# Two transformer layers with attention, expert feed-forward blocks and layer normalisation

A Trainium2 kernel in Tile, and a series of changes to it. Each change is traced through the code, then its result is given.

The kernel keeps four batches of activations in the SBUF tiles `X` and runs four stages over them: causal attention, attention with gated experts, attention with a relative bias, and an expert-choice feed-forward block. In `head`, TensorE writes scores into a `ps` tile, ScalarE takes the exponential into `pr`, `transpose_tiles` turns `pr` into `prT` through `pt` tiles, and TensorE accumulates the result in `po`, which VectorE scales into `z`. Operands of the next pair are prepared before the heads of the current pair, from two-buffer tags of `work` and, in the stage with a relative bias, from two alternating sets of `rows` and `cols` tiles. PSUM holds three pools: `ps` tiles of two banks each, and `pt` and `po` tiles of one bank each. The framework derives every semaphore from the tile accesses, and a tile that reuses a slot waits for the accesses of the tile that held it.

## The inputs

The reference program's inputs, by name, type and shape:

~~~text
L0_attn_x: float32 [4, 1024, 128]
L0_attn_W_Q: float32 [16, 64, 128]
L0_attn_W_K: float32 [16, 64, 128]
L0_attn_W_V: float32 [16, 64, 128]
L0_attn_W_O: float32 [16, 128, 64]
L0_ffn_Wq: float32 [128, 2560]
L0_ffn_Wkv: float32 [128, 5120]
L0_ffn_Ws: float32 [128, 40]
L0_ffn_Wd: float32 [128, 40]
L0_ffn_Wo: float32 [64, 640]
L1_attn_Wq: float32 [128, 1024]
L1_attn_Wk: float32 [128, 1024]
L1_attn_Wv: float32 [128, 1024]
L1_attn_Wo: float32 [1024, 128]
L1_attn_rel_bias: float32 [32, 16]
L1_ffn_Wg: float32 [128, 16]
L1_ffn_bg: float32 [16]
L1_ffn_w1: float32 [16, 128, 128]
L1_ffn_b1: float32 [16, 1]
L1_ffn_w2: float32 [16, 128, 128]
L1_ffn_b2: float32 [16, 1]
L1_ffn_w3: float32 [16, 128, 128]
L1_ffn_b3: float32 [16, 1]
~~~

## The kernel

This version passes the check below.

~~~python
from contextlib import ExitStack
import concourse.bass as bass
import concourse.tile as tile
from concourse import mybir
from concourse.masks import make_causal_mask, make_identity
from concourse._compat import with_exitstack
F32 = mybir.dt.float32
AF = mybir.ActivationFunctionType
ALU = mybir.AluOpType
AX = mybir.AxisListType
P = 128
B = 4
S = 1024
D = 128
NT = S // P
H = 16
NPAIR = H // 2
DH = 64
HF = 8
E5 = 5
TOPH = 3
NE = 16
TOPK = 32
EPS = 1e-5
NEG = -1e10
@with_exitstack
def blocks_kernel(
    ctx: ExitStack,
    tc: tile.TileContext,
    x_in: bass.AP,
    a0_wq: bass.AP,
    a0_wk: bass.AP,
    a0_wv: bass.AP,
    a0_wo: bass.AP,
    f0_wq: bass.AP,
    f0_wkv: bass.AP,
    f0_ws: bass.AP,
    f0_wd: bass.AP,
    f0_wo: bass.AP,
    a1_wq: bass.AP,
    a1_wk: bass.AP,
    a1_wv: bass.AP,
    a1_wo: bass.AP,
    rel_bias: bass.AP,
    wg: bass.AP,
    bg: bass.AP,
    w1: bass.AP,
    b1: bass.AP,
    w2: bass.AP,
    b2: bass.AP,
    w3: bass.AP,
    b3: bass.AP,
    c_bucket: bass.AP,
    c_blocks: bass.AP,
    c_far: bass.AP,
    out: bass.AP,
):
    nc = tc.nc
    const = ctx.enter_context(tc.tile_pool(name="const", bufs=1))
    wA = ctx.enter_context(tc.tile_pool(name="wA", bufs=1))
    work = ctx.enter_context(tc.tile_pool(name="work", bufs=2))
    small = ctx.enter_context(tc.tile_pool(name="small", bufs=4))
    dram = ctx.enter_context(tc.tile_pool(name="dram", bufs=1, space=bass.MemoryType.DRAM))
    ps_s = ctx.enter_context(tc.tile_pool(name="ps_s", bufs=2, space=bass.MemoryType.PSUM))
    ps_t = ctx.enter_context(tc.tile_pool(name="ps_t", bufs=2, space=bass.MemoryType.PSUM))
    ps_o = ctx.enter_context(tc.tile_pool(name="ps_o", bufs=2, space=bass.MemoryType.PSUM))
    X = []
    for b in range(B):
        xb = const.tile([P, NT, D], F32, name=f"x{b}", tag=f"x{b}")
        X.append(xb)
    def load_x(b):
        nc.sync.dma_start(X[b], x_in[b].rearrange("(t p) d -> p t d", p=P))
    def load_attn(wq, wk, wv, wo, n):
        ws = []
        for w, tag in ((wq, "wq"), (wk, "wk"), (wv, "wv")):
            t = wA.tile([P, H * DH], F32, name=f"{tag}{n}", tag=tag)
            nc.sync.dma_start(t, w)
            ws.append(t)
        t = wA.tile([P, NPAIR, D], F32, name=f"wo{n}", tag="wo")
        nc.sync.dma_start(t, wo.rearrange("(c p) e -> p c e", p=P))
        return (*ws, t)
    load_x(0)
    attn0 = load_attn(a0_wq, a0_wk, a0_wv, a0_wo, 0)
    for b in range(1, B):
        load_x(b)
    ident = const.tile([P, P], F32, name="ident")
    make_identity(nc, ident)
    mask = const.tile([P, P], F32, name="mask")
    make_causal_mask(nc, mask, NEG)
    flip = [0]
    def evac(dst, src):
        flip[0] ^= 1
        if flip[0]:
            nc.vector.tensor_copy(dst, src)
        else:
            nc.scalar.copy(dst, src)
    def transpose_tiles(dst, src, n):
        for g in range(0, n, 4):
            m = min(4, n - g)
            pt = ps_t.tile([P, 512], F32, name="pt", tag="pt")
            for t in range(m):
                nc.tensor.transpose(pt[:, t * P : (t + 1) * P], src(g + t), ident)
            evac(dst[:, g * P : (g + m) * P], pt[:, : m * P])
    def x_transposed(b):
        xT = work.tile([P, S], F32, name="xT", tag="xT")
        transpose_tiles(xT, lambda t: X[b][:, t, :], NT)
        return xT
    def layernorm(b):
        st = small.tile([P, NT, 6], F32, name="st", tag="st")
        mv = small.tile([P, NT, 2], F32, name="mv", tag="mv")
        for t in range(NT):
            nc.vector.bn_stats(st[:, t, :], X[b][:, t, :])
            nc.vector.bn_aggr(mv[:, t, :], st[:, t, :])
        rs = small.tile([P, NT], F32, name="rs", tag="rs")
        nc.vector.tensor_scalar_add(rs, mv[:, :, 1], EPS)
        nc.scalar.activation(rs, rs, AF.Sqrt)
        nc.vector.reciprocal(rs, rs)
        for t in range(NT):
            nc.vector.tensor_scalar(
                X[b][:, t, :], X[b][:, t, :], mv[:, t, 0:1], rs[:, t : t + 1],
                ALU.subtract, ALU.mult,
            )
    def projected(w, lo, xT):
        ps = ps_s.tile([P, S], F32, name="ps", tag="ps")
        for c in range(0, S, 512):
            nc.tensor.matmul(
                ps[:, c : c + 512], w[:, lo : lo + P], xT[:, c : c + 512], start=True, stop=True
            )
        return ps
    def values(w, lo, xT):
        v = work.tile([P, NT, P], F32, name="v", tag="v")
        ps = ps_s.tile([P, S], F32, name="ps", tag="ps")
        for t in range(NT):
            nc.tensor.matmul(
                ps[:, t * P : (t + 1) * P], xT[:, t * P : (t + 1) * P], w[:, lo : lo + P],
                start=True, stop=True,
            )
        evac(v[:, : NT // 2, :], ps[:, : S // 2].rearrange("p (t c) -> p t c", c=P))
        evac(v[:, NT // 2 :, :], ps[:, S // 2 :].rearrange("p (t c) -> p t c", c=P))
        return v
    def head(rT, cT, v, z, bias=None, causal=False):
        sums = small.tile([P, NT], F32, name="sums", tag="sums")
        po = ps_o.tile([P, NT, DH], F32, name="po", tag="po")
        for i in range(NT):
            n = i + 1 if causal else NT
            w = n * P
            ps = ps_s.tile([P, S], F32, name="ps", tag="ps")
            for c in range(0, w, 512):
                e = min(w, c + 512)
                nc.tensor.matmul(
                    ps[:, c:e], rT[:, i * P : (i + 1) * P], cT[:, c:e], start=True, stop=True
                )
            if causal:
                dg = ps[:, i * P : w]
                nc.vector.tensor_tensor(dg, dg, mask, ALU.add)
            if bias is not None:
                lo, hi = max(0, i - 1), min(NT, i + 2)
                near = ps[:, lo * P : hi * P]
                nc.vector.tensor_tensor(
                    near, near, bias[:, (lo - i + 1) * P : (hi - i + 1) * P], ALU.add
                )
            nmax = small.tile([P, 1], F32, name="nmax", tag="nmax")
            nc.vector.tensor_reduce(nmax, ps[:, :w], AX.X, ALU.max, negate=True)
            pr = work.tile([P, S], F32, name="pr", tag="pr", bufs=3)
            nc.scalar.activation(
                pr[:, :w], ps[:, :w], AF.Exp, bias=nmax, accum_out=sums[:, i : i + 1]
            )
            prT = work.tile([P, S], F32, name="prT", tag="prT", bufs=3)
            transpose_tiles(prT, lambda t: pr[:, t * P : (t + 1) * P], n)
            for t in range(n):
                nc.tensor.matmul(
                    po[:, i, :], prT[:, t * P : (t + 1) * P], v(t),
                    start=(t == 0), stop=(t == n - 1),
                )
        rec = small.tile([P, NT], F32, name="rec", tag="rec")
        nc.vector.reciprocal(rec, sums)
        nc.vector.tensor_tensor(
            z, po, rec.unsqueeze(2).to_broadcast([P, NT, DH]), ALU.mult
        )
    def add_to_x(b, ps):
        nc.vector.tensor_tensor(
            X[b], X[b], ps.rearrange("p (t d) -> p t d", d=D), ALU.add
        )
    def project_out(b, pair, z, wo):
        zT = work.tile([P, S], F32, name="zT", tag="zT")
        transpose_tiles(zT, lambda t: z[:, t, :], NT)
        ps = ps_s.tile([P, S], F32, name="ps", tag="ps")
        for t in range(NT):
            nc.tensor.matmul(
                ps[:, t * D : (t + 1) * D], zT[:, t * P : (t + 1) * P], wo[:, pair, :],
                start=True, stop=True,
            )
        add_to_x(b, ps)
    wF_stack = ExitStack()
    wF = wF_stack.enter_context(tc.tile_pool(name="wF", bufs=1))
    gq = wF.tile([P, HF * E5 * DH], F32, name="gq")
    gkv = wF.tile([P, 2 * HF * E5 * DH], F32, name="gkv")
    gsd = wF.tile([P, 2 * HF * E5], F32, name="gsd")
    go = wF.tile([P, 3, D], F32, name="go")
    nc.sync.dma_start(gq, f0_wq)
    nc.sync.dma_start(gkv, f0_wkv)
    nc.sync.dma_start(gsd[:, : HF * E5], f0_ws)
    nc.sync.dma_start(gsd[:, HF * E5 :], f0_wd)
    nc.sync.dma_start(go[:, 0:2, :], f0_wo[: 2 * P].rearrange("(c p) m -> p c m", p=P))
    nc.sync.dma_start(go[:DH, 2, :], f0_wo[2 * P :])
    rb = small.tile([2 * H, H], F32, name="rb", tag="rb", bufs=1)
    nc.scalar.dma_start(rb, rel_bias)
    oh = work.tile([2 * H, 512], F32, name="oh", tag="rT")
    nc.scalar.dma_start(oh, c_bucket)
    pb = ps_t.tile([P, 512], F32, name="pb", tag="pt")
    nc.tensor.matmul(pb[:H, :], rb, oh, start=True, stop=True)
    tb = work.tile([H, 512], F32, name="tb", tag="cT")
    nc.vector.tensor_copy(tb, pb[:H, :])
    tb_d = dram.tile([H, P, 512], F32, name="tb_d")
    nc.scalar.dma_start(tb_d, tb.unsqueeze(1).to_broadcast([H, P, 512]))
    shifted = tb_d[:, :, :]
    wq, wk, wv, wo = attn0
    for b in range(B):
        xT = x_transposed(b)
        def prepare0(pair):
            ps = projected(wk, pair * P, xT)
            rT = work.tile([P, S], F32, name="rT", tag="rT")
            nc.scalar.mul(rT, ps, DH**-0.5)
            ps = projected(wq, pair * P, xT)
            cT = work.tile([P, S], F32, name="cT", tag="cT")
            nc.vector.tensor_copy(cT, ps)
            return rT, cT, values(wv, pair * P, xT)
        ready = prepare0(0)
        for pair in range(NPAIR):
            rT, cT, v = ready
            if pair + 1 < NPAIR:
                ready = prepare0(pair + 1)
            z = work.tile([P, NT, P], F32, name="z", tag="z")
            for j in range(2):
                f = slice(j * DH, (j + 1) * DH)
                head(rT[f, :], cT[f, :], lambda t: v[:, t, f], z[:, :, f], causal=True)
            project_out(b, pair, z, wo)
        layernorm(b)
    attn1 = load_attn(a1_wq, a1_wk, a1_wv, a1_wo, 1)
    NG = NT * 2 * HF
    GS = 2 * HF * E5
    with tc.tile_pool(name="s2", bufs=1) as s2:
        for b in range(B):
            xT = x_transposed(b)
            ps = ps_s.tile([P, S], F32, name="ps", tag="ps")
            for t in range(NT):
                nc.tensor.matmul(
                    ps[:, t * P : t * P + GS], xT[:, t * P : (t + 1) * P], gsd, start=True, stop=True
                )
            sg = s2.tile([P, NT, GS], F32, name="sg", tag="sg")
            nc.scalar.activation(
                sg, ps.rearrange("p (t c) -> p t c", c=P)[:, :, :GS], AF.Sigmoid
            )
            sg5 = sg.rearrange("p t (g e) -> p (t g) e", e=E5)
            lose = s2.tile([P, NG, E5], F32, name="lose", tag="lose")
            nc.gpsimd.memset(lose, 0.0)
            for j in range(E5):
                for lo, hi, op in ((0, j, ALU.is_gt), (j + 1, E5, ALU.is_ge)):
                    if lo == hi:
                        continue
                    cmp = s2.tile([P, NG, E5], F32, name="cmp", tag="cmp")
                    nc.vector.tensor_tensor(
                        cmp[:, :, lo:hi],
                        sg5[:, :, j : j + 1].to_broadcast([P, NG, hi - lo]),
                        sg5[:, :, lo:hi],
                        op,
                    )
                    nc.vector.tensor_tensor(
                        lose[:, :, lo:hi], lose[:, :, lo:hi], cmp[:, :, lo:hi], ALU.add
                    )
            md = s2.tile([P, NT, GS], F32, name="md", tag="md")
            nc.vector.tensor_scalar(
                md.rearrange("p t c -> p (t c)"), lose.rearrange("p g e -> p (g e)"),
                float(TOPH), None, ALU.is_lt,
            )
            gate = s2.tile([P, NT, GS], F32, name="gate", tag="gate")
            nc.gpsimd.tensor_tensor(gate, sg, md, ALU.mult)
            G = s2.tile([P, NT, E5, DH], F32, name="G", tag="G")
            NC2 = 2 * E5 * DH
            def mixed(w, lo, gates, dst, t, engine):
                ps = ps_s.tile([P, S], F32, name="ps", tag="ps")
                for c, e in ((0, 512), (512, NC2)):
                    nc.tensor.matmul(
                        ps[:, c:e], xT[:, t * P : (t + 1) * P], w[:, lo + c : lo + e],
                        start=True, stop=True,
                    )
                tmp = s2.tile([P, 2, E5, DH], F32, name="tmp", tag="tmp", bufs=3)
                nc.vector.tensor_tensor(
                    tmp.rearrange("p h e d -> p (h e) d"),
                    ps[:, :NC2].rearrange("p (g d) -> p g d", d=DH),
                    gates.unsqueeze(2).to_broadcast([P, 2 * E5, DH]),
                    ALU.mult,
                )
                if engine is nc.vector:
                    nc.vector.tensor_reduce(
                        dst, tmp.rearrange("p h e d -> p h d e"), AX.X, ALU.add
                    )
                else:
                    nc.gpsimd.tensor_tensor(
                        tmp[:, :, 0:2, :], tmp[:, :, 0:2, :], tmp[:, :, 2:4, :], ALU.add
                    )
                    nc.gpsimd.tensor_tensor(
                        tmp[:, :, 0, :], tmp[:, :, 0, :], tmp[:, :, 1, :], ALU.add
                    )
                    nc.gpsimd.tensor_tensor(dst, tmp[:, :, 0, :], tmp[:, :, 4, :], ALU.add)
            def prepare1(pair):
                nq = s2.tile([P, NT, P], F32, name="nq", tag="nq")
                nk = s2.tile([P, NT, P], F32, name="nk", tag="nk")
                v = work.tile([P, NT, P], F32, name="v", tag="v")
                half = HF * E5
                for t in range(NT):
                    gs = gate[:, t, pair * 2 * E5 : (pair + 1) * 2 * E5]
                    gd = gate[:, t, half + pair * 2 * E5 : half + (pair + 1) * 2 * E5]
                    split = lambda a: a[:, t, :].rearrange("p (h d) -> p h d", d=DH)
                    mixed(gq, pair * NC2, gd, split(nq), t, nc.vector)
                    mixed(gkv, pair * NC2, gs, split(nk), t, nc.gpsimd)
                    mixed(gkv, half * DH + pair * NC2, gs, split(v), t, nc.gpsimd)
                rT = work.tile([P, S], F32, name="rT", tag="rT")
                for g in range(0, NT, 4):
                    pt = ps_t.tile([P, 512], F32, name="pt", tag="pt")
                    for t in range(4):
                        nc.tensor.transpose(pt[:, t * P : (t + 1) * P], nq[:, g + t, :], ident)
                    nc.scalar.mul(rT[:, g * P : (g + 4) * P], pt, DH**-0.5)
                cT = work.tile([P, S], F32, name="cT", tag="cT")
                transpose_tiles(cT, lambda t: nk[:, t, :], NT)
                return rT, cT, v
            ready = prepare1(0)
            for pair in range(HF // 2):
                rT, cT, v = ready
                if pair + 1 < HF // 2:
                    ready = prepare1(pair + 1)
                z = work.tile([P, NT, P], F32, name="z", tag="z")
                for j in range(2):
                    h = 2 * pair + j
                    f = slice(j * DH, (j + 1) * DH)
                    head(rT[f, :], cT[f, :], lambda t: v[:, t, f], z[:, :, f])
                    for g in range(0, NT, 2):
                        za = z[:, g : g + 2, f].unsqueeze(2).to_broadcast([P, 2, E5, DH])
                        ma = (
                            md[:, g : g + 2, HF * E5 + h * E5 : HF * E5 + (h + 1) * E5]
                            .unsqueeze(3)
                            .to_broadcast([P, 2, E5, DH])
                        )
                        if h == 0:
                            nc.gpsimd.tensor_tensor(G[:, g : g + 2], za, ma, ALU.mult)
                        else:
                            zm = s2.tile([P, 2, E5, DH], F32, name="zm", tag="zm", bufs=2)
                            nc.gpsimd.tensor_tensor(zm, za, ma, ALU.mult)
                            nc.gpsimd.tensor_tensor(
                                G[:, g : g + 2], G[:, g : g + 2], zm, ALU.add
                            )
            py = ps_s.tile([P, S], F32, name="py", tag="ps")
            for t in range(NT):
                gt = G[:, t].rearrange("p e d -> p (e d)")
                pt = ps_t.tile([P, 512], F32, name="pt", tag="pt")
                nc.tensor.transpose(pt[:, 0:P], gt[:, 0:P], ident)
                nc.tensor.transpose(pt[:, P : 2 * P], gt[:, P : 2 * P], ident)
                nc.tensor.transpose(pt[:DH, 2 * P : 3 * P], gt[:, 2 * P :], ident)
                GT = s2.tile([P, 3, P], F32, name="GT", tag="GT", bufs=2)
                evac(GT[:, 0:2, :], pt[:, : 2 * P].rearrange("p (c t) -> p c t", c=2))
                evac(GT[:DH, 2, :], pt[:DH, 2 * P : 3 * P])
                for c, k in ((0, P), (1, P), (2, DH)):
                    nc.tensor.matmul(
                        py[:, t * D : (t + 1) * D], GT[:k, c, :], go[:k, c, :],
                        start=(c == 0), stop=(c == 2),
                    )
            add_to_x(b, py)
            layernorm(b)
    wF_stack.close()
    wM = ctx.enter_context(tc.tile_pool(name="wM", bufs=1))
    experts = []
    for w, tag in ((w1, "w1"), (w2, "w2"), (w3, "w3")):
        t = wM.tile([P, NE, D], F32, name=tag, tag=tag)
        nc.sync.dma_start(t, w.rearrange("e d o -> d e o"))
        experts.append(t)
    wg32 = wM.tile([P, TOPK], F32, name="wg32")
    nc.gpsimd.memset(wg32, 0.0)
    nc.sync.dma_start(wg32[:, :NE], wg)
    bgc = wM.tile([TOPK, 1], F32, name="bgc")
    nc.gpsimd.memset(bgc, 0.0)
    nc.sync.dma_start(bgc[:NE, :], bg.unsqueeze(1))
    b1c = wM.tile([P, NE], F32, name="b1c")
    nc.sync.dma_start(b1c, b1.rearrange("e o -> (e o)").partition_broadcast(P))
    b2c = wM.tile([P, NE], F32, name="b2c")
    nc.sync.dma_start(b2c, b2.rearrange("e o -> (e o)").partition_broadcast(P))
    b3c = wM.tile([P, 4], F32, name="b3c")
    with nc.allow_non_contiguous_dma(reason="sixteen biases"):
        for q in range(4):
            nc.sync.dma_start(
                b3c[q * TOPK : (q + 1) * TOPK, :],
                b3.rearrange("(g q) o -> q (g o)", q=4)[q].partition_broadcast(TOPK),
            )
    slots = wM.tile([P, TOPK], F32, name="slots")
    nc.gpsimd.iota(
        slots, [[1, TOPK]], base=1, channel_multiplier=0, allow_small_or_imprecise_dtypes=True
    )
    lg = wM.tile([P, S], F32, name="lg")
    with tc.tile_pool(name="s3", bufs=1) as s3:
        near = s3.tile([P, H, 3 * P], F32, name="near")
        nc.sync.dma_start(
            near, bass.AP(shifted.tensor, shifted.offset + 127, [[511, P], [P * 512, H], [1, 3 * P]])
        )
        far = s3.tile([P, H, NT], F32, name="far")
        fr, cn, cp = slice(DH, DH + NT), None, None
        ends = s3.tile([P, 2, H], F32, name="ends")
        nc.sync.dma_start(ends[fr, 0, :], rel_bias[15].partition_broadcast(NT))
        nc.sync.dma_start(ends[fr, 1, :], rel_bias[31].partition_broadcast(NT))
        sides = s3.tile([P, 2, NT], F32, name="sides")
        nc.sync.dma_start(sides[fr], c_far)
        fpos = s3.tile([P, H, NT], F32, name="fpos")
        for side, dst in ((0, far), (1, fpos)):
            nc.gpsimd.tensor_tensor(
                dst[fr],
                ends[fr, side, :].unsqueeze(2).to_broadcast([NT, H, NT]),
                sides[fr, side, :].unsqueeze(1).to_broadcast([NT, H, NT]),
                ALU.mult,
            )
        nc.gpsimd.tensor_tensor(far[fr], far[fr], fpos[fr], ALU.add)
        K = DH + NT
        rows, cols = [], []
        for n in range(4):
            t = s3.tile([K, S], F32, name=f"row{n}", tag=f"row{n}")
            nc.sync.dma_start(t[fr, :], c_blocks)
            rows.append(t)
            cols.append(s3.tile([K, S], F32, name=f"col{n}", tag=f"col{n}"))
        wq, wk, wv, wo = attn1
        turn = [0]
        for b in range(B):
            xT = x_transposed(b)
            def prepare3(pair):
                k = turn[0] % 2
                turn[0] += 1
                ops = [(rows[2 * k + j], cols[2 * k + j]) for j in range(2)]
                ps = projected(wq, pair * P, xT)
                for j in range(2):
                    nc.scalar.mul(ops[j][0][:DH, :], ps[j * DH : (j + 1) * DH, :], H**-0.5)
                ps = projected(wk, pair * P, xT)
                for j in range(2):
                    evac(ops[j][1][:DH, :], ps[j * DH : (j + 1) * DH, :])
                    nc.gpsimd.tensor_copy(
                        ops[j][1][fr, :].rearrange("p (t c) -> p t c", c=P),
                        far[fr, 2 * pair + j, :].unsqueeze(2).to_broadcast([NT, NT, P]),
                    )
                return ops, values(wv, pair * P, xT)
            ready = prepare3(0)
            for pair in range(NPAIR):
                ops, v = ready
                if pair + 1 < NPAIR:
                    ready = prepare3(pair + 1)
                z = work.tile([P, NT, P], F32, name="z", tag="z")
                for j in range(2):
                    f = slice(j * DH, (j + 1) * DH)
                    head(
                        ops[j][0], ops[j][1], lambda t: v[:, t, f], z[:, :, f],
                        bias=near[:, 2 * pair + j, :],
                    )
                project_out(b, pair, z, wo)
            layernorm(b)
            xT = x_transposed(b)
            ps = ps_s.tile([P, S], F32, name="ps", tag="ps")
            for c in range(0, S, 512):
                nc.tensor.matmul(
                    ps[:TOPK, c : c + 512], wg32, xT[:, c : c + 512], start=True, stop=True
                )
            nc.vector.tensor_scalar(
                lg[b * TOPK : (b + 1) * TOPK, :], ps[:TOPK, :], bgc, None, ALU.add
            )
    s4 = ctx.enter_context(tc.tile_pool(name="s4", bufs=2))
    nmax = small.tile([P, 1], F32, name="nmax", tag="nmax")
    nc.vector.tensor_reduce(nmax, lg, AX.X, ALU.max, negate=True)
    probs = work.tile([P, S], F32, name="probs", tag="rT")
    tot = small.tile([P, 1], F32, name="tot", tag="tot")
    nc.scalar.activation(probs, lg, AF.Exp, bias=nmax, accum_out=tot)
    nc.vector.reciprocal(tot, tot)
    nc.vector.tensor_scalar_mul(probs, probs, tot)
    cur = probs
    for r in range(TOPK // 8):
        top8 = small.tile([P, 8], F32, name="top8", tag="top8")
        nc.vector.max(top8, cur)
        nxt = work.tile([P, S], F32, name="left", tag="cT")
        nc.vector.match_replace(nxt, top8, cur, -1.0)
        cur = nxt
    chosen = work.tile([P, S], F32, name="chosen", tag="v")
    nc.vector.tensor_scalar(chosen, cur, 0.0, None, ALU.is_lt)
    slot = work.tile([P, S], F32, name="slot", tag="z")
    nc.vector.tensor_tensor_scan(slot, chosen, chosen, 0.0, ALU.add, ALU.max)
    nc.vector.tensor_tensor(slot, slot, chosen, ALU.mult)
    slotT = work.tile([P, S], F32, name="slotT", tag="zT")
    transpose_tiles(slotT, lambda t: slot[:, t * P : (t + 1) * P], NT)
    probT = work.tile([P, S], F32, name="probT", tag="xT")
    transpose_tiles(probT, lambda t: probs[:, t * P : (t + 1) * P], NT)
    for b in range(B):
        back = s4.tile([P, 4, S], F32, name="back", tag="back")
        pg = ps_o.tile([P, 512], F32, name="pg", tag="po")
        for t in range(NT):
            at = slice(t * P + b * TOPK, t * P + b * TOPK + NE)
            pick = s4.tile([P, NE, TOPK], F32, name="pick", tag="pick", bufs=8)
            nc.vector.tensor_tensor(
                pick,
                slotT[:, at].unsqueeze(2).to_broadcast([P, NE, TOPK]),
                slots.unsqueeze(1).to_broadcast([P, NE, TOPK]),
                ALU.is_equal,
            )
            nc.tensor.matmul(
                pg, X[b][:, t, :], pick.rearrange("p e s -> p (e s)"),
                start=(t == 0), stop=(t == NT - 1),
            )
            nc.gpsimd.tensor_tensor(
                pick, pick, probT[:, at].unsqueeze(2).to_broadcast([P, NE, TOPK]), ALU.mult
            )
            pt = ps_t.tile([P, 512], F32, name="pt", tag="pt")
            for g in range(4):
                nc.tensor.transpose(
                    pt[:, g * P : (g + 1) * P],
                    pick[:, 4 * g : 4 * g + 4, :].rearrange("p e s -> p (e s)"),
                    ident,
                )
            evac(back[:, :, t * P : (t + 1) * P], pt.rearrange("p (g t) -> p g t", g=4))
        act = s4.tile([P, NE, TOPK], F32, name="tok", tag="tok")
        evac(act, pg.rearrange("p (e s) -> p e s", s=TOPK))
        for n, (w, bias) in enumerate(((experts[0], b1c), (experts[1], b2c))):
            pt = ps_t.tile([P, 512], F32, name="pt", tag="pt")
            for e in range(NE):
                nc.tensor.matmul(
                    pt[:, e * TOPK : (e + 1) * TOPK], w[:, e, :], act[:, e, :],
                    start=True, stop=True,
                )
            h = s4.tile([P, NE, TOPK], F32, name=f"h{n}", tag=f"h{n}")
            nc.vector.tensor_tensor(
                h, pt.rearrange("p (e s) -> p e s", s=TOPK),
                bias.unsqueeze(2).to_broadcast([P, NE, TOPK]), ALU.add,
            )
            nc.scalar.activation(h, h, AF.Relu)
            act = h
        pt = ps_t.tile([P, 512], F32, name="pt", tag="pt")
        for e in range(NE):
            q, g = e % 4, e // 4
            nc.tensor.matmul(
                pt[q * TOPK : (q + 1) * TOPK, g * P : (g + 1) * P], act[:, e, :], experts[2][:, e, :],
                start=True, stop=True,
            )
        h3 = s4.tile([P, 4, D], F32, name="h3", tag="h3")
        nc.vector.tensor_tensor(
            h3, pt.rearrange("p (g o) -> p g o", g=4),
            b3c.unsqueeze(2).to_broadcast([P, 4, D]), ALU.add,
        )
        ps = ps_s.tile([P, S], F32, name="ps", tag="ps")
        for t in range(NT):
            for g in range(4):
                nc.tensor.matmul(
                    ps[:, t * D : (t + 1) * D], back[:, g, t * P : (t + 1) * P], h3[:, g, :],
                    start=(g == 0), stop=(g == 3),
                )
        add_to_x(b, ps)
        layernorm(b)
        nc.sync.dma_start(out[b].rearrange("(t p) d -> p t d", p=P), X[b])
def _constants():
    import numpy as np
    starts = [0, 1, 2, 3, 4, 5, 6, 7, 8, 12, 16, 23, 32, 46, 64, 91]
    r = np.arange(-255, 256)
    bucket = np.searchsorted(starts, np.abs(r), side="right") - 1 + 16 * (r > 0)
    c_bucket = np.zeros((32, 512), np.float32)
    c_bucket[bucket, r + 255] = 1.0
    c_blocks = np.repeat(np.eye(NT, dtype=np.float32), P, axis=1)
    i, j = np.meshgrid(np.arange(NT), np.arange(NT), indexing="ij")
    c_far = np.stack([j < i - 1, j > i + 1], axis=1).astype(np.float32)
    return {"c_bucket": c_bucket, "c_blocks": c_blocks, "c_far": c_far}
def kernel(**inputs):
    import numpy as np
    import concourse.bacc as bacc
    from concourse.bass_utils import run_bass_kernel_spmd
    a = {k: np.asarray(v) for k, v in inputs.items()}
    flat = lambda w: w.reshape(H * DH, D).T
    arrays = {
        "x": a["L0_attn_x"],
        "a0_wq": flat(a["L0_attn_W_Q"]),
        "a0_wk": flat(a["L0_attn_W_K"]),
        "a0_wv": flat(a["L0_attn_W_V"]),
        "a0_wo": a["L0_attn_W_O"].transpose(0, 2, 1).reshape(H * DH, D),
        "f0_wq": a["L0_ffn_Wq"],
        "f0_wkv": a["L0_ffn_Wkv"],
        "f0_ws": a["L0_ffn_Ws"],
        "f0_wd": a["L0_ffn_Wd"],
        "f0_wo": a["L0_ffn_Wo"].reshape(DH, E5, D).transpose(1, 0, 2).reshape(E5 * DH, D),
        "a1_wq": a["L1_attn_Wq"],
        "a1_wk": a["L1_attn_Wk"],
        "a1_wv": a["L1_attn_Wv"],
        "a1_wo": a["L1_attn_Wo"],
        "rel_bias": a["L1_attn_rel_bias"],
        "wg": a["L1_ffn_Wg"],
        "bg": a["L1_ffn_bg"],
        "w1": a["L1_ffn_w1"],
        "b1": a["L1_ffn_b1"],
        "w2": a["L1_ffn_w2"],
        "b2": a["L1_ffn_b2"],
        "w3": a["L1_ffn_w3"],
        "b3": a["L1_ffn_b3"],
        **_constants(),
    }
    nc = bacc.Bacc("TRN2", target_bir_lowering=False, num_devices=1)
    sent, args = {}, []
    for name, v in arrays.items():
        v = np.ascontiguousarray(v)
        sent[f"in_{name}_dram"] = v
        args.append(
            nc.dram_tensor(
                f"in_{name}_dram", v.shape, mybir.dt.from_np(v.dtype), kind="ExternalInput"
            ).ap()
        )
    args.append(nc.dram_tensor("out_dram", (B, S, D), F32, kind="ExternalOutput").ap())
    with tile.TileContext(nc) as tc:
        blocks_kernel(tc, *args)
    r = run_bass_kernel_spmd(nc, [sent], core_ids=[0])
    return r.results[0]["out_dram"]
~~~

## The check

Each version is built for the chip and then run in the instruction-level simulator with its race detector on. The run must end, and the outputs must be finite and agree with the reference within bounds. A version can fail by a data race (a PSUM bank conflict among them), a semaphore race, a deadlock, NaN or inf, wrong values, a read of memory that it has not written, or a refusal by the build. The simulator fills memory that was never written with NaN and refuses most reads of bytes that still belong to an earlier tile. Tile gives a tile its slot at its first write; tiles of one tag take their slots in the order in which the code first writes them, while other ready work may be reordered; a deadlock over slots is found when the kernel is built.

## Change 1, to the kernel above

~~~diff
--- before.py
+++ after.py
@@ -62,8 +62,8 @@
     small = ctx.enter_context(tc.tile_pool(name="small", bufs=4))
     dram = ctx.enter_context(tc.tile_pool(name="dram", bufs=1, space=bass.MemoryType.DRAM))
     ps_s = ctx.enter_context(tc.tile_pool(name="ps_s", bufs=2, space=bass.MemoryType.PSUM))
-    ps_t = ctx.enter_context(tc.tile_pool(name="ps_t", bufs=2, space=bass.MemoryType.PSUM))
-    ps_o = ctx.enter_context(tc.tile_pool(name="ps_o", bufs=2, space=bass.MemoryType.PSUM))
+    ps_t = ctx.enter_context(tc.tile_pool(name="ps_t", bufs=3, space=bass.MemoryType.PSUM))
+    ps_o = ctx.enter_context(tc.tile_pool(name="ps_o", bufs=1, space=bass.MemoryType.PSUM))
     X = []
     for b in range(B):
         xb = const.tile([P, NT, D], F32, name=f"x{b}", tag=f"x{b}")
@@ -94,7 +94,7 @@
             nc.vector.tensor_copy(dst, src)
         else:
             nc.scalar.copy(dst, src)
-    def transpose_tiles(dst, src, n):
+    def transpose_tiles(dst, src, n, copy=evac):
         for g in range(0, n, 4):
             m = min(4, n - g)
             pt = ps_t.tile([P, 512], F32, name="pt", tag="pt")
@@ -166,7 +166,7 @@
                 pr[:, :w], ps[:, :w], AF.Exp, bias=nmax, accum_out=sums[:, i : i + 1]
             )
             prT = work.tile([P, S], F32, name="prT", tag="prT", bufs=3)
-            transpose_tiles(prT, lambda t: pr[:, t * P : (t + 1) * P], n)
+            transpose_tiles(prT, lambda t: pr[:, t * P : (t + 1) * P], n, nc.scalar.copy)
             for t in range(n):
                 nc.tensor.matmul(
                     po[:, i, :], prT[:, t * P : (t + 1) * P], v(t),
~~~

The change gives `ps_t` three buffers and `ps_o` one, adds a `copy=evac` parameter to `transpose_tiles`, and passes `nc.scalar.copy` for it in `head`. Two things are to be checked: whether the one `po` slot is released by its last reader before the next `head` or `pg` first writes it, and whether the evacuation that `transpose_tiles` performs fills all of `prT` that the matmuls read.

In `head`, `po` is read once, by `z, po, rec.unsqueeze(2).to_broadcast([P, NT, DH]), ALU.mult`. That VectorE multiply needs the eight columns of `sums` and the eight groups `po[:, i, :]`, all traced above it. The next `head` writes its first `po` matmul below it. A `pg` tile, also `tag="po"`, is read by `evac(act, pg.rearrange("p (e s) -> p e s", s=TOPK))` before the next batch writes the following `pg`. Each wait for the one slot therefore points at earlier code and ends. Two `ps` tiles take four banks, so 4 + 3 + 1 = 8.

The body of `transpose_tiles` still prints `evac(dst[:, g * P : (g + m) * P], pt[:, : m * P])`, so `copy` is bound and never called. With `m = min(4, n - g)` the groups cover columns 0 to n * P: for n = 5 they write 512 and then 128. The matmuls read `prT[:, t * P : (t + 1) * P]` for t below n, the same 640 columns, and each waits for the copy that wrote them.

Verdict: it passes the check.

Result: the version passed the check.

## Change 2, to the kernel above

~~~diff
--- before.py
+++ after.py
@@ -61,9 +61,9 @@
     work = ctx.enter_context(tc.tile_pool(name="work", bufs=2))
     small = ctx.enter_context(tc.tile_pool(name="small", bufs=4))
     dram = ctx.enter_context(tc.tile_pool(name="dram", bufs=1, space=bass.MemoryType.DRAM))
-    ps_s = ctx.enter_context(tc.tile_pool(name="ps_s", bufs=2, space=bass.MemoryType.PSUM))
-    ps_t = ctx.enter_context(tc.tile_pool(name="ps_t", bufs=2, space=bass.MemoryType.PSUM))
-    ps_o = ctx.enter_context(tc.tile_pool(name="ps_o", bufs=2, space=bass.MemoryType.PSUM))
+    ps_s = ctx.enter_context(tc.tile_pool(name="ps_s", bufs=3, space=bass.MemoryType.PSUM))
+    ps_t = ctx.enter_context(tc.tile_pool(name="ps_t", bufs=1, space=bass.MemoryType.PSUM))
+    ps_o = ctx.enter_context(tc.tile_pool(name="ps_o", bufs=1, space=bass.MemoryType.PSUM))
     X = []
     for b in range(B):
         xb = const.tile([P, NT, D], F32, name=f"x{b}", tag=f"x{b}")
~~~

The change gives `ps_s` three buffers and leaves `ps_t` and `ps_o` with one each. Two things are to be checked: whether the three pools together fit in the eight PSUM banks of a partition, and whether every `pt` and `po` tile can be evacuated without waiting on a later tile of the same tag.

A `ps` tile is `[P, S]` in fp32, 4 KiB per partition. `pt` and `pg` are `[P, 512]` and `po` is `[P, NT, DH]`, each 2 KiB. The Trainium skill's page "PSUM — Partial Sum Buffer" gives eight banks of 2 KiB, so three `ps` slots take six banks, and one `pt` and one `po` take the remaining two.

In `transpose_tiles` a `pt` tile receives up to four transposes and is read by one `evac`. The bias table's `pb` is read by one `tensor_copy`, `prepare1` reads its `pt` with `nc.scalar.mul`, and the expert layers read theirs with one `ALU.add`. The `GT` loop reads its `pt` with two `evac` calls, and the `back` loop with one. Such a reader may wait for its destination: `prT` with `bufs=3` takes the slot of row i - 3, whose matmuls are traced earlier and need only earlier `pt` tiles. The `rT` of pair + 1 takes the slot of pair - 1, whose heads are already traced. `GT` takes the slot of step t - 2, and `back`, `h0`, `h1` and `h3` take those of batch b - 2, all read above.

`po` is read into `z`, and `pg` into `act`, above the next write of that tag. Every wait points backwards in the code, so no circle forms.

Verdict: it passes the check.

Result: the version passed the check.

## Change 3, to the kernel above

~~~diff
--- before.py
+++ after.py
@@ -203,17 +203,6 @@
     nc.sync.dma_start(gsd[:, HF * E5 :], f0_wd)
     nc.sync.dma_start(go[:, 0:2, :], f0_wo[: 2 * P].rearrange("(c p) m -> p c m", p=P))
     nc.sync.dma_start(go[:DH, 2, :], f0_wo[2 * P :])
-    rb = small.tile([2 * H, H], F32, name="rb", tag="rb", bufs=1)
-    nc.scalar.dma_start(rb, rel_bias)
-    oh = work.tile([2 * H, 512], F32, name="oh", tag="rT")
-    nc.scalar.dma_start(oh, c_bucket)
-    pb = ps_t.tile([P, 512], F32, name="pb", tag="pt")
-    nc.tensor.matmul(pb[:H, :], rb, oh, start=True, stop=True)
-    tb = work.tile([H, 512], F32, name="tb", tag="cT")
-    nc.vector.tensor_copy(tb, pb[:H, :])
-    tb_d = dram.tile([H, P, 512], F32, name="tb_d")
-    nc.scalar.dma_start(tb_d, tb.unsqueeze(1).to_broadcast([H, P, 512]))
-    shifted = tb_d[:, :, :]
     wq, wk, wv, wo = attn0
     for b in range(B):
         xT = x_transposed(b)
@@ -396,9 +385,20 @@
     )
     lg = wM.tile([P, S], F32, name="lg")
     with tc.tile_pool(name="s3", bufs=1) as s3:
+        rb = s3.tile([2 * H, H], F32, name="rb")
+        nc.sync.dma_start(rb, rel_bias)
+        oh = s3.tile([2 * H, 512], F32, name="oh")
+        nc.sync.dma_start(oh, c_bucket)
+        pt = ps_t.tile([P, 512], F32, name="pt", tag="pt")
+        nc.tensor.matmul(pt[:H, :], rb, oh, start=True, stop=True)
+        tb = s3.tile([H, 512], F32, name="tb")
+        nc.vector.tensor_copy(tb, pt[:H, :])
+        tb_d = dram.tile([H, 512], F32, name="tb_d")
+        nc.sync.dma_start(tb_d, tb)
         near = s3.tile([P, H, 3 * P], F32, name="near")
+        td = tb_d[:, :]
         nc.sync.dma_start(
-            near, bass.AP(shifted.tensor, shifted.offset + 127, [[511, P], [P * 512, H], [1, 3 * P]])
+            near, bass.AP(td.tensor, td.offset + 127, [[-1, P], [512, H], [1, 3 * P]])
         )
         far = s3.tile([P, H, NT], F32, name="far")
         fr, cn, cp = slice(DH, DH + NT), None, None
~~~

The change builds the bias table inside `s3`, stores it once in a smaller `tb_d`, and loads `near` with a partition step of -1. Two things are to be checked: whether the pattern `[[-1, P], [512, H], [1, 3 * P]]` addresses the same table entries as before and stays inside `tb_d`, and whether the load of `near` is ordered after the DMA that writes `tb_d`.

`tb_d` is now `[H, 512]`, 8192 entries. The pattern reads entry 127 - p + 512 * h + j, with p to 127, h to 15 and j to 383. The lowest is 0 and the highest 127 + 7680 + 383 = 8190, so it stays inside. The removed line read 127 + 511 * p + 65536 * h + j, which is copy p of head h at 127 - p + j, the same table entry.

The pattern names `td.tensor`, so the load of `near` is a read of `tb_d` and waits for the full completion count of `nc.sync.dma_start(tb_d, tb)`. Order holds.

What decides is the direction of the first dimension. `[[-1, P], [512, H], [1, 3 * P]]` pairs its dim 0, a count of 128 with a step of -1, with the partitions of `near`. neuron-cc cannot compile a DRAM source whose dim 0 steps backwards; a backward step through DRAM is accepted in a later dim only. The removed code stored 128 copies of each row so that this step was 511. Here dim 0 itself runs backwards, and `run_bass_kernel_spmd` cannot compile the load.

Verdict: the build refuses it.

Result: the version was refused by the build.

~~~text
ValueError: I-24275: neuron-cc cannot compile the DMA traced at kernel.py:400. Its source access pattern on tb_d_24272 is [[-1, 128], [512, 16], [1, 384]] ([step, count] in elements, after Bass reshaped it to match the other side), starting at element 127. Dim 0 has a step of -1, and only a later dim may step backwards through DRAM. Issue one DMA for each step of dim 0, or copy in forward order and reorder afterwards (a matmul with a flipped identity reverses the partitions of finite values).
  line 613, in kernel: r = run_bass_kernel_spmd(nc, [sent], core_ids=[0])
~~~

## Change 4, on top of change 1

~~~diff
--- before.py
+++ after.py
@@ -100,7 +100,7 @@
             pt = ps_t.tile([P, 512], F32, name="pt", tag="pt")
             for t in range(m):
                 nc.tensor.transpose(pt[:, t * P : (t + 1) * P], src(g + t), ident)
-            evac(dst[:, g * P : (g + m) * P], pt[:, : m * P])
+            copy(dst[:, g * P : (g + m) * P], pt[:, : m * P])
     def x_transposed(b):
         xT = work.tile([P, S], F32, name="xT", tag="xT")
         transpose_tiles(xT, lambda t: X[b][:, t, :], NT)
~~~

The change makes `transpose_tiles` evacuate through its `copy` argument, so `head` fills `prT` with `nc.scalar.copy` while other callers keep `evac`. Two things are to be checked: whether `nc.scalar.copy` accepts the same destination and PSUM source and writes every `prT` column the matmuls read, and whether the ScalarE work of `head` can always proceed with three `pt` slots and one `po` slot.

`evac` already calls `nc.scalar.copy(dst, src)` on its second branch, with an SBUF slice and a PSUM slice in fp32. The call `copy(dst[:, g * P : (g + m) * P], pt[:, : m * P])` passes the same two slices. With `m = min(4, n - g)` its groups write columns 0 to n * P of `prT`. The matmuls read `prT[:, t * P : (t + 1) * P]` for t below n, which are those columns. Callers that pass three arguments get `evac`, and either engine it picks writes the whole slice.

In `head` ScalarE runs `AF.Exp` into `pr` and then one or two copies per row. A copy needs its transposes, which need a `pt` slot; the tile three earlier frees that slot at its own evacuation. It also needs a `prT` slot, held by row i - 3 until that row's `po` matmuls end. The first `po` matmuls of a head wait for the one `po` slot, which the previous head's VectorE multiply into `z` frees. That multiply needs the exponentials and copies of the previous head and a `z` slot that pair - 2 has left, all traced earlier. Each chain ends in work traced earlier, so no circle forms.

Verdict: it passes the check.

Result: the version passed the check.

## Change 5, to the kernel above

~~~diff
--- before.py
+++ after.py
@@ -465,10 +465,10 @@
             nc.vector.tensor_scalar(
                 lg[b * TOPK : (b + 1) * TOPK, :], ps[:TOPK, :], bgc, None, ALU.add
             )
-    s4 = ctx.enter_context(tc.tile_pool(name="s4", bufs=2))
+    s4 = ctx.enter_context(tc.tile_pool(name="s4", bufs=1))
     nmax = small.tile([P, 1], F32, name="nmax", tag="nmax")
     nc.vector.tensor_reduce(nmax, lg, AX.X, ALU.max, negate=True)
-    probs = work.tile([P, S], F32, name="probs", tag="rT")
+    probs = s4.tile([P, S], F32, name="probs")
     tot = small.tile([P, 1], F32, name="tot", tag="tot")
     nc.scalar.activation(probs, lg, AF.Exp, bias=nmax, accum_out=tot)
     nc.vector.reciprocal(tot, tot)
~~~

The change gives `s4` one buffer by default and moves `probs` from the `rT` tag of `work` to its own tile in `s4`. Two things are to be checked: whether each single-slot tile such as `back` or `h3` is released by its readers before the next batch first writes it, and whether `probs` keeps its slot until the transposes into `probT` have read it.

In the expert loop `back`, `tok`, `h0`, `h1` and `h3` now have one slot each, while `pick` keeps `bufs=8`. The 32 matmuls with `back[:, g, t * P : (t + 1) * P], h3[:, g, :]` are the readers of `back` and `h3`. `tok`, `h0` and `h1` are each read by the 16 matmuls of the following layer. All of these are traced before batch b + 1. Of the `pt` tiles they need only batch b's, which are first written before any `pt` of batch b + 1. When the next batch's first `evac` into `back` waits, it can hold `pt` slots, but batch b needs none of them, so its readers finish and free `back`.

`probs` is the only tile of its tag in `s4`, so nothing can displace it. Round 0 of `nc.vector.match_replace(nxt, top8, cur, -1.0)` reads it and writes `nxt` under `tag="cT"`, which leaves the values intact for the eight transposes into `probT`. In size, `s4` is 4 + 16 + 16 + 2 + 2 + 2 + 2 = 44 KiB, below the 64 KiB that two buffers took.

Verdict: it passes the check.

Result: the version passed the check.

## Change 6, on top of change 5

~~~diff
--- before.py
+++ after.py
@@ -396,9 +396,20 @@
     )
     lg = wM.tile([P, S], F32, name="lg")
     with tc.tile_pool(name="s3", bufs=1) as s3:
+        rb = s3.tile([2 * H, H], F32, name="rb")
+        nc.sync.dma_start(rb, rel_bias)
+        oh = s3.tile([2 * H, 512], F32, name="oh")
+        nc.sync.dma_start(oh, c_bucket)
+        pt = ps_t.tile([P, 512], F32, name="pt", tag="pt")
+        nc.tensor.matmul(pt[:H, :], rb, oh, start=True, stop=True)
+        tb = s3.tile([H, 512], F32, name="tb")
+        nc.vector.tensor_copy(tb, pt[:H, :])
+        tb_d = dram.tile([H, 512], F32, name="tb_d")
+        nc.sync.dma_start(tb_d, tb)
         near = s3.tile([P, H, 3 * P], F32, name="near")
+        td = tb_d[:, :]
         nc.sync.dma_start(
-            near, bass.AP(shifted.tensor, shifted.offset + 127, [[511, P], [P * 512, H], [1, 3 * P]])
+            near, bass.AP(td.tensor, td.offset + 127, [[-1, P], [512, H], [1, 3 * P]])
         )
         far = s3.tile([P, H, NT], F32, name="far")
         fr, cn, cp = slice(DH, DH + NT), None, None
@@ -477,69 +488,77 @@
     for r in range(TOPK // 8):
         top8 = small.tile([P, 8], F32, name="top8", tag="top8")
         nc.vector.max(top8, cur)
-        nxt = work.tile([P, S], F32, name="left", tag="cT")
+        nxt = s4.tile([P, S], F32, name="left", tag="left", bufs=2)
         nc.vector.match_replace(nxt, top8, cur, -1.0)
         cur = nxt
-    chosen = work.tile([P, S], F32, name="chosen", tag="v")
+    chosen = s4.tile([P, S], F32, name="chosen")
     nc.vector.tensor_scalar(chosen, cur, 0.0, None, ALU.is_lt)
-    slot = work.tile([P, S], F32, name="slot", tag="z")
+    slot = s4.tile([P, S], F32, name="slot")
     nc.vector.tensor_tensor_scan(slot, chosen, chosen, 0.0, ALU.add, ALU.max)
     nc.vector.tensor_tensor(slot, slot, chosen, ALU.mult)
-    slotT = work.tile([P, S], F32, name="slotT", tag="zT")
+    slotT = s4.tile([P, S], F32, name="slotT")
     transpose_tiles(slotT, lambda t: slot[:, t * P : (t + 1) * P], NT)
-    probT = work.tile([P, S], F32, name="probT", tag="xT")
+    probT = s4.tile([P, S], F32, name="probT")
     transpose_tiles(probT, lambda t: probs[:, t * P : (t + 1) * P], NT)
+    NS = NE * TOPK
+    tokT = s4.tile([P, NE, B, TOPK], F32, name="tokT")
+    spread = []
     for b in range(B):
-        back = s4.tile([P, 4, S], F32, name="back", tag="back")
-        pg = ps_o.tile([P, 512], F32, name="pg", tag="po")
+        pick = s4.tile([P, NT, NE, TOPK], F32, name="pick", tag="pick")
+        pt = ps_t.tile([P, 512], F32, name="pt", tag="pt")
         for t in range(NT):
             at = slice(t * P + b * TOPK, t * P + b * TOPK + NE)
-            pick = s4.tile([P, NE, TOPK], F32, name="pick", tag="pick", bufs=8)
             nc.vector.tensor_tensor(
-                pick,
+                pick[:, t],
                 slotT[:, at].unsqueeze(2).to_broadcast([P, NE, TOPK]),
                 slots.unsqueeze(1).to_broadcast([P, NE, TOPK]),
                 ALU.is_equal,
             )
             nc.tensor.matmul(
-                pg, X[b][:, t, :], pick.rearrange("p e s -> p (e s)"),
+                pt, X[b][:, t, :], pick[:, t].rearrange("p e s -> p (e s)"),
                 start=(t == 0), stop=(t == NT - 1),
             )
+        evac(tokT[:, :, b, :], pt.rearrange("p (e s) -> p e s", s=TOPK))
+        for t in range(NT):
+            at = slice(t * P + b * TOPK, t * P + b * TOPK + NE)
             nc.gpsimd.tensor_tensor(
-                pick, pick, probT[:, at].unsqueeze(2).to_broadcast([P, NE, TOPK]), ALU.mult
-            )
+                pick[:, t], pick[:, t],
+                probT[:, at].unsqueeze(2).to_broadcast([P, NE, TOPK]), ALU.mult,
+            )
+        back = s4.tile([P, 4, S], F32, name=f"back{b}", tag=f"back{b}")
+        for g in range(4):
+            transpose_tiles(
+                back[:, g, :],
+                lambda t: pick[:, t, 4 * g : 4 * g + 4, :].rearrange("p e s -> p (e s)"),
+                NT,
+            )
+        spread.append(back)
+    act = tokT.rearrange("p e b s -> p e (b s)")
+    for n, (w, bias) in enumerate(((experts[0], b1c), (experts[1], b2c))):
+        h = s4.tile([P, NE, P], F32, name=f"h{n}", tag=f"h{n}")
+        for g in range(0, NE, 4):
             pt = ps_t.tile([P, 512], F32, name="pt", tag="pt")
-            for g in range(4):
-                nc.tensor.transpose(
-                    pt[:, g * P : (g + 1) * P],
-                    pick[:, 4 * g : 4 * g + 4, :].rearrange("p e s -> p (e s)"),
-                    ident,
-                )
-            evac(back[:, :, t * P : (t + 1) * P], pt.rearrange("p (g t) -> p g t", g=4))
-        act = s4.tile([P, NE, TOPK], F32, name="tok", tag="tok")
-        evac(act, pg.rearrange("p (e s) -> p e s", s=TOPK))
-        for n, (w, bias) in enumerate(((experts[0], b1c), (experts[1], b2c))):
-            pt = ps_t.tile([P, 512], F32, name="pt", tag="pt")
-            for e in range(NE):
+            for e in range(4):
                 nc.tensor.matmul(
-                    pt[:, e * TOPK : (e + 1) * TOPK], w[:, e, :], act[:, e, :],
+                    pt[:, e * P : (e + 1) * P], w[:, g + e, :], act[:, g + e, :],
                     start=True, stop=True,
                 )
-            h = s4.tile([P, NE, TOPK], F32, name=f"h{n}", tag=f"h{n}")
-            nc.vector.tensor_tensor(
-                h, pt.rearrange("p (e s) -> p e s", s=TOPK),
-                bias.unsqueeze(2).to_broadcast([P, NE, TOPK]), ALU.add,
-            )
-            nc.scalar.activation(h, h, AF.Relu)
-            act = h
+            for e in range(4):
+                nc.scalar.activation(
+                    h[:, g + e, :], pt[:, e * P : (e + 1) * P], AF.Relu,
+                    bias=bias[:, g + e : g + e + 1],
+                )
+        act = h
+    for b in range(B):
         pt = ps_t.tile([P, 512], F32, name="pt", tag="pt")
         for e in range(NE):
             q, g = e % 4, e // 4
             nc.tensor.matmul(
-                pt[q * TOPK : (q + 1) * TOPK, g * P : (g + 1) * P], act[:, e, :], experts[2][:, e, :],
+                pt[q * TOPK : (q + 1) * TOPK, g * P : (g + 1) * P],
+                act[:, e, b * TOPK : (b + 1) * TOPK], experts[2][:, e, :],
                 start=True, stop=True,
             )
-        h3 = s4.tile([P, 4, D], F32, name="h3", tag="h3")
+        h3 = s4.tile([P, 4, D], F32, name="h3", tag="h3", bufs=2)
         nc.vector.tensor_tensor(
             h3, pt.rearrange("p (g o) -> p g o", g=4),
             b3c.unsqueeze(2).to_broadcast([P, 4, D]), ALU.add,
@@ -548,7 +567,7 @@
         for t in range(NT):
             for g in range(4):
                 nc.tensor.matmul(
-                    ps[:, t * D : (t + 1) * D], back[:, g, t * P : (t + 1) * P], h3[:, g, :],
+                    ps[:, t * D : (t + 1) * D], spread[b][:, g, t * P : (t + 1) * P], h3[:, g, :],
                     start=(g == 0), stop=(g == 3),
                 )
         add_to_x(b, ps)
~~~

The change rebuilds the bias table inside `s3`, leaving the earlier build in place, and runs expert layers one and two for all batches together from tiles in `s4`. The change rebuilds the bias table inside `s3`: two things are to be checked: whether the `s4` tiles, four `back` tiles among them, fit in SBUF beside the pools still open, and whether the second `tb_d` is fully written before `near` reads it.

`s4` now declares, in KiB per partition: `probs` 4, `left` 2 × 4, `chosen`, `slot`, `slotT` and `probT` 4 each, `tokT` 8, `pick` 16, `back0` to `back3` 16 each, `h0` and `h1` 8 each, and `h3` 2 × 2. The sum is 136. The Trainium skill's page "SBUF — State Buffer" leaves about 208 KiB usable. Still open are `const` with 17, `wA` with 16, `work` with 18 slots of 4, which is 72, and `wM` with three weights of 8 and `lg` of 4. Those 133 leave at most 75, before `small` is counted. `s3` and `wF` are already closed, so nothing more comes free, and the pool cannot be placed.

The first `tb_d` has no reader left, and `near` waits for the write of the second. A second fault is dim 0 of that load, which steps -1 through DRAM. It is met only in `run_bass_kernel_spmd`, after `blocks_kernel` has had to place its pools.

Verdict: the build refuses it.

Result: the version was refused by the build.

~~~text
ValueError: Not enough space for pool "s4" with 136 kb per partition, max_allocated=0 in MemoryType.SB. There was 72.59375 kb per partition left
  Pool allocated at kernel.py:479
  line 631, in kernel: blocks_kernel(tc, *args)
~~~

## Change 7, to the kernel above

~~~diff
--- before.py
+++ after.py
@@ -62,8 +62,8 @@
     small = ctx.enter_context(tc.tile_pool(name="small", bufs=4))
     dram = ctx.enter_context(tc.tile_pool(name="dram", bufs=1, space=bass.MemoryType.DRAM))
     ps_s = ctx.enter_context(tc.tile_pool(name="ps_s", bufs=2, space=bass.MemoryType.PSUM))
-    ps_t = ctx.enter_context(tc.tile_pool(name="ps_t", bufs=2, space=bass.MemoryType.PSUM))
-    ps_o = ctx.enter_context(tc.tile_pool(name="ps_o", bufs=2, space=bass.MemoryType.PSUM))
+    ps_t = ctx.enter_context(tc.tile_pool(name="ps_t", bufs=3, space=bass.MemoryType.PSUM))
+    ps_o = ctx.enter_context(tc.tile_pool(name="ps_o", bufs=1, space=bass.MemoryType.PSUM))
     X = []
     for b in range(B):
         xb = const.tile([P, NT, D], F32, name=f"x{b}", tag=f"x{b}")
~~~

The change moves one PSUM buffer from `ps_o` to `ps_t`, giving them one and three. Two things are to be checked: whether `ps_s`, `ps_t` and `ps_o` together fit in the eight PSUM banks, and whether the single `po` slot is free of its last reader, in `head` or in the evacuation of `pg`, whenever the next tile of that tag is first written.

A `ps` tile is `[P, S]` in fp32, 4096 bytes per partition or two banks, and `ps_s` keeps two of them, so four banks. `pt` is `[P, 512]`, 2048 bytes, and three of them take three banks. `po` with `[P, NT, DH]` and `pg` with `[P, 512]` are also 2048 bytes and share one slot, so one bank. The total is eight.

Within one `head`, TensorE writes `po[:, i, :]` for eight values of i, and VectorE reads the whole tile in the multiply into `z`. The multiply needs `rec`, hence `sums`, which the eight `AF.Exp` calls above it filled. The next `head` first writes its `po` below that multiply, so its matmul waits for a VectorE instruction whose inputs are all traced earlier.

The first `pg` follows the last multiply of the bias attention. Each later `pg` follows `evac(act, pg.rearrange("p (e s) -> p e s", s=TOPK))` of the preceding batch, which needs that batch's eight matmuls and a `tok` slot. No reader waits for the tile that follows it.

Verdict: it passes the check.

Result: the version passed the check.

## Change 8, on top of change 5

~~~diff
--- before.py
+++ after.py
@@ -203,17 +203,6 @@
     nc.sync.dma_start(gsd[:, HF * E5 :], f0_wd)
     nc.sync.dma_start(go[:, 0:2, :], f0_wo[: 2 * P].rearrange("(c p) m -> p c m", p=P))
     nc.sync.dma_start(go[:DH, 2, :], f0_wo[2 * P :])
-    rb = small.tile([2 * H, H], F32, name="rb", tag="rb", bufs=1)
-    nc.scalar.dma_start(rb, rel_bias)
-    oh = work.tile([2 * H, 512], F32, name="oh", tag="rT")
-    nc.scalar.dma_start(oh, c_bucket)
-    pb = ps_t.tile([P, 512], F32, name="pb", tag="pt")
-    nc.tensor.matmul(pb[:H, :], rb, oh, start=True, stop=True)
-    tb = work.tile([H, 512], F32, name="tb", tag="cT")
-    nc.vector.tensor_copy(tb, pb[:H, :])
-    tb_d = dram.tile([H, P, 512], F32, name="tb_d")
-    nc.scalar.dma_start(tb_d, tb.unsqueeze(1).to_broadcast([H, P, 512]))
-    shifted = tb_d[:, :, :]
     wq, wk, wv, wo = attn0
     for b in range(B):
         xT = x_transposed(b)
@@ -396,9 +385,20 @@
     )
     lg = wM.tile([P, S], F32, name="lg")
     with tc.tile_pool(name="s3", bufs=1) as s3:
+        rb = s3.tile([2 * H, H], F32, name="rb")
+        nc.sync.dma_start(rb, rel_bias)
+        oh = s3.tile([2 * H, 512], F32, name="oh")
+        nc.sync.dma_start(oh, c_bucket)
+        pt = ps_t.tile([P, 512], F32, name="pt", tag="pt")
+        nc.tensor.matmul(pt[:H, :], rb, oh, start=True, stop=True)
+        tb = s3.tile([H, 512], F32, name="tb")
+        nc.vector.tensor_copy(tb, pt[:H, :])
+        tb_d = dram.tile([H, 512], F32, name="tb_d")
+        nc.sync.dma_start(tb_d, tb)
         near = s3.tile([P, H, 3 * P], F32, name="near")
+        td = tb_d[:, :]
         nc.sync.dma_start(
-            near, bass.AP(shifted.tensor, shifted.offset + 127, [[511, P], [P * 512, H], [1, 3 * P]])
+            near, bass.AP(td.tensor, td.offset + 127, [[-1, P], [512, H], [1, 3 * P]])
         )
         far = s3.tile([P, H, NT], F32, name="far")
         fr, cn, cp = slice(DH, DH + NT), None, None
@@ -477,61 +477,68 @@
     for r in range(TOPK // 8):
         top8 = small.tile([P, 8], F32, name="top8", tag="top8")
         nc.vector.max(top8, cur)
-        nxt = work.tile([P, S], F32, name="left", tag="cT")
+        nxt = s4.tile([P, S], F32, name="left", tag="left", bufs=2)
         nc.vector.match_replace(nxt, top8, cur, -1.0)
         cur = nxt
-    chosen = work.tile([P, S], F32, name="chosen", tag="v")
+    chosen = s4.tile([P, S], F32, name="chosen")
     nc.vector.tensor_scalar(chosen, cur, 0.0, None, ALU.is_lt)
-    slot = work.tile([P, S], F32, name="slot", tag="z")
+    slot = s4.tile([P, S], F32, name="slot")
     nc.vector.tensor_tensor_scan(slot, chosen, chosen, 0.0, ALU.add, ALU.max)
     nc.vector.tensor_tensor(slot, slot, chosen, ALU.mult)
-    slotT = work.tile([P, S], F32, name="slotT", tag="zT")
+    slotT = s4.tile([P, S], F32, name="slotT")
     transpose_tiles(slotT, lambda t: slot[:, t * P : (t + 1) * P], NT)
-    probT = work.tile([P, S], F32, name="probT", tag="xT")
+    probT = s4.tile([P, S], F32, name="probT")
     transpose_tiles(probT, lambda t: probs[:, t * P : (t + 1) * P], NT)
+    NS = NE * TOPK
+    tokT = s4.tile([P, NE, B, TOPK], F32, name="tokT")
+    spread = []
     for b in range(B):
-        back = s4.tile([P, 4, S], F32, name="back", tag="back")
-        pg = ps_o.tile([P, 512], F32, name="pg", tag="po")
+        pick = s4.tile([P, NT, NE, TOPK], F32, name="pick", tag="pick")
+        pt = ps_t.tile([P, 512], F32, name="pt", tag="pt")
         for t in range(NT):
             at = slice(t * P + b * TOPK, t * P + b * TOPK + NE)
-            pick = s4.tile([P, NE, TOPK], F32, name="pick", tag="pick", bufs=8)
             nc.vector.tensor_tensor(
-                pick,
+                pick[:, t],
                 slotT[:, at].unsqueeze(2).to_broadcast([P, NE, TOPK]),
                 slots.unsqueeze(1).to_broadcast([P, NE, TOPK]),
                 ALU.is_equal,
             )
             nc.tensor.matmul(
-                pg, X[b][:, t, :], pick.rearrange("p e s -> p (e s)"),
+                pt, X[b][:, t, :], pick[:, t].rearrange("p e s -> p (e s)"),
                 start=(t == 0), stop=(t == NT - 1),
             )
+        evac(tokT[:, :, b, :], pt.rearrange("p (e s) -> p e s", s=TOPK))
+        for t in range(NT):
+            at = slice(t * P + b * TOPK, t * P + b * TOPK + NE)
             nc.gpsimd.tensor_tensor(
-                pick, pick, probT[:, at].unsqueeze(2).to_broadcast([P, NE, TOPK]), ALU.mult
-            )
+                pick[:, t], pick[:, t],
+                probT[:, at].unsqueeze(2).to_broadcast([P, NE, TOPK]), ALU.mult,
+            )
+        back = s4.tile([P, 4, S], F32, name=f"back{b}", tag=f"back{b}")
+        for g in range(4):
+            transpose_tiles(
+                back[:, g, :],
+                lambda t: pick[:, t, 4 * g : 4 * g + 4, :].rearrange("p e s -> p (e s)"),
+                NT,
+            )
+        spread.append(back)
+    act = tokT.rearrange("p e b s -> p e (b s)")
+    for n, (w, bias) in enumerate(((experts[0], b1c), (experts[1], b2c))):
+        h = s4.tile([P, NE, P], F32, name=f"h{n}", tag=f"h{n}")
+        for g in range(0, NE, 4):
             pt = ps_t.tile([P, 512], F32, name="pt", tag="pt")
-            for g in range(4):
-                nc.tensor.transpose(
-                    pt[:, g * P : (g + 1) * P],
-                    pick[:, 4 * g : 4 * g + 4, :].rearrange("p e s -> p (e s)"),
-                    ident,
-                )
-            evac(back[:, :, t * P : (t + 1) * P], pt.rearrange("p (g t) -> p g t", g=4))
-        act = s4.tile([P, NE, TOPK], F32, name="tok", tag="tok")
-        evac(act, pg.rearrange("p (e s) -> p e s", s=TOPK))
-        for n, (w, bias) in enumerate(((experts[0], b1c), (experts[1], b2c))):
-            pt = ps_t.tile([P, 512], F32, name="pt", tag="pt")
-            for e in range(NE):
+            for e in range(4):
                 nc.tensor.matmul(
-                    pt[:, e * TOPK : (e + 1) * TOPK], w[:, e, :], act[:, e, :],
+                    pt[:, e * P : (e + 1) * P], w[:, g + e, :], act[:, g + e, :],
                     start=True, stop=True,
                 )
-            h = s4.tile([P, NE, TOPK], F32, name=f"h{n}", tag=f"h{n}")
-            nc.vector.tensor_tensor(
-                h, pt.rearrange("p (e s) -> p e s", s=TOPK),
-                bias.unsqueeze(2).to_broadcast([P, NE, TOPK]), ALU.add,
-            )
-            nc.scalar.activation(h, h, AF.Relu)
-            act = h
+            for e in range(4):
+                nc.scalar.activation(
+                    h[:, g + e, :], pt[:, e * P : (e + 1) * P], AF.Relu,
+                    bias=bias[:, g + e : g + e + 1],
+                )
+        act = h
+    for b in range(B):
         pt = ps_t.tile([P, 512], F32, name="pt", tag="pt")
         for e in range(NE):
             q, g = e % 4, e // 4
~~~

The change moves the bias table into `s3` and runs expert layers one and two for all batches together, leaving the operands of the final per-batch loop as printed. Two things are to be checked: whether `act[:, e, :]` and `back` in that loop have the shape and batch that the `TOPK`-row slices of `pt` and `X[b]` require, and whether the `s4` tiles fit in SBUF beside the open pools.

After the layer loop `act` is `h`, declared `h = s4.tile([P, NE, P], F32, name=f"h{n}", tag=f"h{n}")`, so `act[:, e, :]` has 128 columns: four batches of 32 slots. A matmul computes `lhsT.T @ rhs`, so its output has as many partitions as `lhsT` has columns, here 128. The final loop still writes `pt[q * TOPK : (q + 1) * TOPK, g * P : (g + 1) * P]`, a slice of `TOPK` = 32 partitions. At b = 0 and e = 0 the two disagree, 128 against 32, and the trace of `blocks_kernel` stops at that matmul.

Further faults lie behind it. `back` in that loop is the last one assigned, `back3`, so every batch would use batch 3's rows. `s4` totals 134 KiB with `h3` at 2, while `const`, `wA`, `work` and `wM` leave less than 75 of 208; its size is known only once `h3`, below this matmul, is declared. The load of `near` steps -1 in dim 0 through DRAM, which is judged in `run_bass_kernel_spmd`, later still. The matmul is traced first.

Verdict: the build refuses it.

Result: the version was refused by the build.

~~~text
AssertionError: matmul output partition dimension mismatch: expected 128 (lhsT free dimension), but got 32
  line 619, in kernel: blocks_kernel(tc, *args)
  line 545, in blocks_kernel: nc.tensor.matmul(
~~~

## Change 9, on top of change 4

~~~diff
--- before.py
+++ after.py
@@ -62,8 +62,8 @@
     small = ctx.enter_context(tc.tile_pool(name="small", bufs=4))
     dram = ctx.enter_context(tc.tile_pool(name="dram", bufs=1, space=bass.MemoryType.DRAM))
     ps_s = ctx.enter_context(tc.tile_pool(name="ps_s", bufs=2, space=bass.MemoryType.PSUM))
-    ps_t = ctx.enter_context(tc.tile_pool(name="ps_t", bufs=3, space=bass.MemoryType.PSUM))
-    ps_o = ctx.enter_context(tc.tile_pool(name="ps_o", bufs=1, space=bass.MemoryType.PSUM))
+    ps_t = ctx.enter_context(tc.tile_pool(name="ps_t", bufs=2, space=bass.MemoryType.PSUM))
+    ps_o = ctx.enter_context(tc.tile_pool(name="ps_o", bufs=2, space=bass.MemoryType.PSUM))
     X = []
     for b in range(B):
         xb = const.tile([P, NT, D], F32, name=f"x{b}", tag=f"x{b}")
~~~

The change returns `ps_t` and `ps_o` to two buffers each, keeping the ScalarE evacuation of `prT` in `head`. Two things are to be checked: whether two `pt` slots suffice for the transposes when every evacuation in `head` is on ScalarE, and whether the two `po` slots, together with `ps_s` and `ps_t`, fit in the eight PSUM banks.

In `head` each row fills one or two `pt` tiles, and each is read once, by `copy(dst[:, g * P : (g + m) * P], pt[:, : m * P])` on ScalarE. With two slots, a `pt` tile's first transpose waits for the copy of the tile two before it. That copy needs its own transposes and a `prT` slot. `prT` has three slots, so row i waits for the `po` matmuls of row i - 3, whose `prT` was filled by copies already traced. The exponentials that share ScalarE need a score tile and a `pr` slot, which row i - 3 frees once its transposes are done, and those use earlier `pt` tiles. Every dependency goes back in the code, so two slots are enough.

Two `ps` tiles of 4 KiB take four banks. Two `pt` tiles of 2 KiB take two, and two `po` tiles of 8 × 64 × 4 = 2048 bytes take two. The sum is exactly eight. With two `po` slots a head can start accumulating while the multiply into `z` of the head before it still reads the other.

Verdict: it passes the check.

Result: the version passed the check.
